# A change to a kernel

A Trainium2 kernel in Tile for eight cores. Each change is traced through the code before it is run; then its result is given, and at the end why.

## The inputs

From the reference program:

~~~python
kernel_name = 'mk_xattn_ffn_d1_seqx_r8_4cc2b4'
~~~

The reference program's inputs, by name, type and shape, before any split over the cores:

~~~text
x: bfloat16 [64, 128, 128]
ctx_1024: bfloat16 [64, 77, 128]
L0_xattn_W_ih: bfloat16 [512, 256]
L0_xattn_W_hh: bfloat16 [512, 128]
L0_xattn_b_ih: bfloat16 [512]
L0_xattn_b_hh: bfloat16 [512]
L0_xattn_Wq: bfloat16 [128, 128]
L0_xattn_Wout: bfloat16 [128, 256]
L0_xattn_b_out: bfloat16 [128]
L0_ffn_gate_w: bfloat16 [8, 128]
L0_ffn_gate_b: bfloat16 [8]
L0_ffn_expert_w: bfloat16 [8, 128, 128]
L0_ffn_expert_b: bfloat16 [8, 128]
~~~

## The kernel

This version passes the check below.

~~~python
from concourse import bass, mybir
from concourse.libnrt import PhysicalAddress, get_dma_mask_from_physical, ultra_logical_to_physical_nc
from concourse.masks import make_identity
BF = mybir.dt.bfloat16
F32 = mybir.dt.float32
I32 = mybir.dt.int32
U32 = mybir.dt.uint32
AF = mybir.ActivationFunctionType
OP = mybir.AluOpType
AX = mybir.AxisListType
ET = mybir.EngineType
NCORE = 8
B = 8
T = 128
D = 128
S = 77
NE = 8
NS = 2
NB = B // NS
NK = 4
HT = T // 2
IBLK = 42
RB = 7
GIDX = (1, 0, 2, 3)
SCORE_LIMIT = 64.0
PERIOD = 2574
LAG = 1470
OFF = dict(PA=0, AF=198, AI=279, DA=402, DS=602, DM=603, A2=811, DH=1003, PK=1225, PW=1334,
           AE=1504, PZ=1732, DR=1931, DSC=2148, A4=2345)
def input_shard_spec():
    r = ("core_a", "core_b", "hbm")
    return {"x": (r, None, None), "ctx_1024": (r, None, None)}
def kernel(tc, ins, outs):
    nc = tc.nc
    x, ctx = ins["x"], ins["ctx_1024"]
    wih, whh = ins["L0_xattn_W_ih"], ins["L0_xattn_W_hh"]
    bih, bhh = ins["L0_xattn_b_ih"], ins["L0_xattn_b_hh"]
    wq, wout, bout = ins["L0_xattn_Wq"], ins["L0_xattn_Wout"], ins["L0_xattn_b_out"]
    gw, gb = ins["L0_ffn_gate_w"], ins["L0_ffn_gate_b"]
    ew, eb = ins["L0_ffn_expert_w"], ins["L0_ffn_expert_b"]
    out = outs[0]
    with tc.sbuf_pool(name="const", bufs=1) as cp:
        x_tok = cp.tile([128, NK, 2, D], BF, name="x_tok")
        ctx_tok = cp.tile([S, B, D], BF, name="ctx_tok")
        wih_n = cp.tile([128, 4, 256], BF, name="wih_n")
        whh_n = cp.tile([128, 4, 128], BF, name="whh_n")
        wq_n = cp.tile([128, 128], BF, name="wq_n")
        wout_n = cp.tile([128, 256], BF, name="wout_n")
        brow = cp.tile([128, 4, 128], BF, name="brow")
        bo_bc = cp.tile([S, 128], BF, name="bo_bc")
        ew_n = cp.tile([128, NE, 128], BF, name="ew_n")
        ebT = cp.tile([128, NE], BF, name="ebT")
        ew_z = cp.tile([128, NE, 128], BF, name="ew_z")
        gw_n = cp.tile([NE, 128], BF, name="gw_n")
        gb_bc = cp.tile([B, NE], BF, name="gb_bc")
        warm = cp.tile([128, 1], F32, name="warm")
        xr = x.rearrange("(k h) (t w) d -> h t k (w d)", h=2, w=2)
        xv = x_tok[:].rearrange("p k w d -> p k (w d)")
        nc.sync.dma_start(out=xv[0:64], in_=xr[0])
        nc.scalar.dma_start(out=xv[64:128], in_=xr[1])
        nc.sync.dma_start(out=wih_n[:], in_=wih.rearrange("(g p) k -> p g k", p=128))
        nc.scalar.dma_start(out=ctx_tok[:], in_=ctx.rearrange("b s c -> s b c"))
        order = tc.manual_schedule(engines={ET.PE, ET.DVE, ET.Pool, ET.Activation})
        order.__enter__()
        nc.gpsimd.memset(brow[:], 0.0)
        nc.sync.dma_start(out=wq_n[:], in_=wq[:, :])
        nc.sync.dma_start(out=wout_n[:], in_=wout[:, :])
        nc.sync.dma_start(out=brow[0:1, :, :], in_=bih.rearrange("(o g n) -> o g n", o=1, g=4))
        nc.sync.dma_start(out=brow[1:2, :, :], in_=bhh.rearrange("(o g n) -> o g n", o=1, g=4))
        nc.sync.dma_start(out=whh_n[:], in_=whh.rearrange("(g p) k -> p g k", p=128))
        nc.sync.dma_start(out=bo_bc[:], in_=bout.rearrange("(o n) -> o n", o=1).to_broadcast((S, 128)))
        nc.sync.dma_start(out=ew_n[:], in_=ew.rearrange("e o d -> o e d"))
        nc.sync.dma_start(out=gw_n[:], in_=gw[:, :])
        nc.sync.dma_start(out=gb_bc[:], in_=gb.rearrange("(o n) -> o n", o=1).to_broadcast((B, NE)))
        nc.sync.dma_start(out=ebT[:], in_=eb.rearrange("e o -> o e"))
        busy = cp.tile([128, 512], BF, name="busy")
        nc.vector.memset(busy[:], 0.0)
        nc.vector.memset(warm[:], 0.0)
        nc.scalar.activation(warm[:], warm[:], AF.Exp)
        ident = cp.tile([128, 128], BF, name="ident")
        make_identity(nc, ident[:])
        ones_w = cp.tile([128, IBLK * NB], BF, name="ones_w")
        nc.vector.memset(ones_w[:], 0.0)
        nc.vector.memset(ones_w[0:2, :], 1.0)
        ones = cp.tile([128, 128], BF, name="ones")
        nc.vector.memset(ones[:], 1.0)
        KT = cp.tile([128, B, 128], BF, name="KT")
        nc.gpsimd.memset(KT[:, :, S:], 0.0)
        V = cp.tile([128, B, 128], BF, name="V")
        nc.gpsimd.memset(V[64:128], 0.0)
        zones = cp.tile([128, 128], BF, name="zones")
        nc.vector.memset(zones[:], 0.0)
        nc.vector.memset(zones[:S, :], 1.0)
        half = cp.tile([128, B], F32, name="half")
        nc.vector.memset(half[:], -0.5)
        TT = [cp.tile([128, 12 * NB + 8], F32, name=f"TT{s}") for s in range(NS)]
        RZ = [cp.tile([128, NB, 2], F32, name=f"RZ{s}") for s in range(NS)]
        d1 = [TT[s][:, 0:4 * NB] for s in range(NS)]
        d0 = [TT[s][:, 4 * NB:8 * NB] for s in range(NS)]
        for s in range(NS):
            nc.gpsimd.memset(TT[s][:], 0.0)
            nc.gpsimd.memset(RZ[s][:], 0.0)
            v1 = d1[s].rearrange("p (j q) -> p j q", q=4)
            v0 = d0[s].rearrange("p (j q) -> p j q", q=4)
            nc.gpsimd.memset(v1[:, :, 1], 1.0)
            nc.gpsimd.memset(v0[:, :, 1], 1.0)
            nc.gpsimd.memset(v0[:, :, 3], 0.5)
        xT = cp.tile([128, B, T], BF, name="xT")
        wx = cp.tile([128, 4, 128], BF, name="wx")
        wa = cp.tile([128, 4, 128], BF, name="wa")
        wh = cp.tile([128, 4, 128], BF, name="wh")
        woc = cp.tile([128, 128], BF, name="woc")
        woh = cp.tile([128, 128], BF, name="woh")
        ctxT = cp.tile([128, B, S], BF, name="ctxT")
        ewT = cp.tile([128, NE, 128], BF, name="ewT")
        gwT = cp.tile([128, NE], F32, name="gwT")
        attnT = cp.tile([128, NK, 2, 2, HT], BF, name="attnT")
        unsafe = cp.tile([1, 1], I32, name="unsafe")
        def ln_stats(src, tag, mid=None):
            st = cp.tile([128, B, 6], F32, name="st" + tag)
            mv = cp.tile([128, B, 2], F32, name="mv" + tag)
            ve = cp.tile([128, B], F32, name="ve" + tag)
            rs = cp.tile([128, B], F32, name="rs" + tag)
            for q in range(2):
                js = range(4 * q, 4 * q + 4)
                cs = slice(4 * q, 4 * q + 4)
                for j in js:
                    nc.vector.bn_stats(out=st[:, j, :], in_=src(j))
                for j in js:
                    nc.vector.bn_aggr(out=mv[:, j, :], in_=st[:, j, :])
                nc.vector.tensor_scalar_add(ve[:, cs], mv[:, cs, 1], 1e-5)
                nc.gpsimd.tensor_tensor(out=rs[:, cs], in0=ve[:, cs], in1=half[:, cs], op=OP.pow)
                if mid and q == 0:
                    mid()
            return mv, rs
        x3 = x_tok[:].rearrange("p k w d -> p (k w) d")
        gpool_cm = tc.psum_pool(name="gp", bufs=1)
        gpool = gpool_cm.__enter__()
        if True:
            GF = [gpool.tile([128, T, NB], F32, name=f"GF{s}") for s in range(NS)]
            GB = [gpool.tile([128, 512], F32, name=f"GI{s}") for s in range(NS)]
            GI = [GB[s][:, 0:IBLK * 3 * NB].rearrange("p (c k b) -> p c k b", k=3, b=NB) for s in range(NS)]
            xp = [GF[s][:].rearrange("p t b -> p (t b)").rearrange("p (j d) -> p j d", d=D) for s in range(NS)]
            def mm(o, l, r, start=False):
                return nc.tensor.matmul(o, l, r, start=start, stop=True, skip_group_check=True)
            def xs(s, t0, n):
                return xT[:, s * NB:(s + 1) * NB, t0:t0 + n].rearrange("p b t -> p t b")
            def refill(s, g, q):
                k = q % 3
                t0 = g * RB
                c0 = t0 % IBLK
                n = min(RB, T - t0)
                dst = GI[s][:, c0:c0 + n, k, :]
                if q < 3:
                    mm(dst, wx[:, GIDX[1 + k], :], xs(s, t0, n), start=(g + q == 0))
                else:
                    mm(dst, brow[:, GIDX[1 + k], :], ones_w[:, 0:n * NB])
            def fill_f(s, q, part):
                dst = GF[s][:, 32 * q:32 * q + 32, :]
                if part == 0:
                    mm(dst, wx[:, 1, :], xs(s, 32 * q, 32), start=(q == 0))
                else:
                    mm(dst, brow[:, 1, :], ones_w[:, 0:128])
            with tc.psum_pool(name="pp", bufs=1) as pp:
                pd = pp.tile([128, 512], F32, name="tx")
                for _ in range(9):
                    nc.tensor.matmul(pd[:], busy[:, 0:128], busy[:])
                xh = cp.tile([128, B, D], BF, name="xh")
                mv1, rs1 = ln_stats(lambda j: x3[:, j, :], "a", lambda: nc.vector.tensor_scalar_mul(wih_n[:, 2, :], wih_n[:, 2, :], 2.0))
                pw_ = pp.tile([128, 8, 128], BF, name="tw")
                for g in (0, 1, 3, 2):
                    nc.tensor.transpose(pw_[:, g, :], wih_n[:, g, 0:128], ident[:])
                for g in range(2):
                    nc.tensor.transpose(pw_[:, 4 + g, :], wout_n[:, 128 * g:128 * g + 128], ident[:])
                pc = []
                for h in range(2):
                    p = pp.tile([128, 4, 128], BF, name=f"tc{h}")
                    for i in range(4):
                        nc.tensor.transpose(p[:, i, :S], ctx_tok[:, 4 * h + i, :], ident[:S, :S])
                    pc.append(p)
                nc.scalar.copy(ctxT[:, 0:4, :], pc[0][:, :, :S])
                nc.scalar.copy(wx[:], pw_[:, 0:4, :])
                nc.scalar.copy(ctxT[:, 4:8, :], pc[1][:, :, :S])
                nc.scalar.mul(brow[0:2, 2, :], brow[0:2, 2, :], 2.0)
                def norm_x(s):
                    for j in range(4 * s, 4 * s + 4):
                        nc.vector.tensor_scalar(out=xh[:, j, :], in0=x3[:, j, :], scalar1=mv1[:, j, 0:1],
                                                scalar2=rs1[:, j:j + 1], op0=OP.subtract, op1=OP.mult)
                def norm_t(s):
                    p = pp.tile([128, 4, 128], BF, name="tx")
                    for i in range(4):
                        nc.tensor.transpose(p[:, i, :], xh[:, 4 * s + i, :], ident[:])
                    nc.scalar.copy(xT[:, 4 * s:4 * s + 4, :].rearrange("p (k h) (t w) -> p k w h t", h=2, w=2),
                                   p[:].rearrange("p (k w) (h t) -> p k w h t", k=2, h=2))
                def fill(s):
                    fill_f(s, 0, 0)
                    fill_f(s, 0, 1)
                    for g in range(2):
                        for q in range(6):
                            refill(s, g, q)
                def kmat(h):
                    pk = pp.tile([128, 4, S], F32, name=f"tc{h}")
                    nc.tensor.matmul(pk[:], wq_n[:], ctxT[:, 4 * h:4 * h + 4, :])
                    nc.scalar.mul(KT[:, 4 * h:4 * h + 4, :S], pk[:], 0.5)
                def vmat(h):
                    pv = pp.tile([S, 4, 128], F32, name=f"tc{h}")
                    for i in range(4):
                        nc.tensor.matmul(pv[:, i, :], ctxT[:, 4 * h + i, :], woc[:], start=(i == 0), stop=True, skip_group_check=True)
                    nc.vector.tensor_tensor(out=V[:S, 4 * h:4 * h + 4, :], in0=pv[:], in1=bo_bc[:].unsqueeze(1).to_broadcast((S, 4, 128)), op=OP.add)
                def warmer(n, name):
                    for _ in range(n):
                        nc.tensor.matmul(pp.tile([128, 512], F32, name=name)[:], busy[:, 0:128], busy[:])
                kmat(0)
                norm_x(0)
                norm_t(0)
                nc.vector.tensor_copy(woc[:], pw_[:, 4, :])
                nc.vector.tensor_scalar_mul(whh_n[:, 2, :], whh_n[:, 2, :], 2.0)
                nc.vector.tensor_scalar_mul(woh[:], pw_[:, 5, :], 0.5)
                norm_x(1)
                kmat(1)
                p = pp.tile([128, 8, 128], BF, name="tw")
                for g in range(4):
                    nc.tensor.transpose(p[:, g, :], whh_n[:, g, :], ident[:])
                for g in range(4):
                    nc.tensor.transpose(p[:, 4 + g, :], wih_n[:, g, 128:256], ident[:])
                nc.scalar.mul(wh[:], p[:, 0:4, :], 0.5)
                vmat(0)
                fill(0)
                norm_t(1)
                vmat(1)
                nc.scalar.copy(wa[:], p[:, 4:8, :])
                fill(1)
                rr = cp.tile([128, B, 2, 2], BF, name="rr")
                rm = cp.tile([128, B, 2, 2], BF, name="rm")
                ones8 = cp.tile([B, 128], F32, name="ones8")
                id8 = cp.tile([B, B], F32, name="id8")
                xb = cp.tile([128, B, D], BF, name="xb")
                x2T = cp.tile([128, B, 2, 128], BF, name="x2T")
                nc.gpsimd.memset(rr[:], 0.0)
                nc.gpsimd.memset(rm[:], 0.0)
                nc.gpsimd.memset(ones8[:], 1.0)
                nc.gpsimd.tensor_copy(id8[:], ident[:B, :B])
                nc.gpsimd.memset(x2T[:], 0.0)
                nc.gpsimd.memset(xb[:], 1.0)
                kneg = cp.tile([128, B, S], BF, name="kneg")
                kabs = cp.tile([128, B, S], BF, name="kabs")
                nc.gpsimd.tensor_scalar(out=kneg[:], in0=KT[:, :, :S], scalar1=-1.0, scalar2=0.0, op0=OP.mult, op1=OP.max)
                nc.gpsimd.tensor_scalar(out=kabs[:], in0=KT[:, :, :S], scalar1=0.0, scalar2=None, op0=OP.max)
                nc.gpsimd.tensor_add(kabs[:], kabs[:], kneg[:])
                nc.gpsimd.tensor_tensor(out=ew_z[:], in0=ew_n[:], in1=ew_n[:, :, 0:1].to_broadcast((128, NE, 128)), op=OP.subtract)
                nc.gpsimd.tensor_copy(ew_z[:, :, 0:1], ebT[:].unsqueeze(2))
                order.__exit__(None, None, None)
            with tc.psum_pool(name="sp", bufs=1) as sp:
                P = 4 * NB + 2
                TF = [cp.tile([128, NB], F32, name=f"TF{s}") for s in range(NS)]
                H = [cp.tile([128, NB], BF, name=f"H{s}") for s in range(NS)]
                EX = [cp.tile([128, NB], BF, name=f"E{s}") for s in range(NS)]
                SB = [sp.tile([128, 8, NB], F32, name=f"SB{s}") for s in range(NS)]
                UX = [sp.tile([128, 64], F32, name=f"UB{s}") for s in range(NS)]
                UB = [UX[s][:, 0:4 * NB].rearrange("p (a b) -> p a b", a=4) for s in range(NS)]
                igo = [TT[s][:, 0:3 * P].rearrange("p (g w) -> p g w", g=3)[:, :, 0:4 * NB].rearrange("p g (j q) -> p g j q", q=4)[:, :, :, 0] for s in range(NS)]
                to = [TT[s][:, 2 * P:2 * P + 4 * NB].rearrange("p (j q) -> p j q", q=4)[:, :, 0] for s in range(NS)]
                aslot = [d1[s].rearrange("p (j q) -> p j q", q=4)[:, :, 2] for s in range(NS)]
                cflat = [SB[s][:, 4:8, :].rearrange("p a b -> p (a b)") for s in range(NS)]
                cst = [cflat[s].rearrange("p (j q) -> p j q", q=4)[:, :, 3] for s in range(NS)]
                ug = [UB[s][:, 0:2, :].rearrange("p a b -> p (a b)") for s in range(NS)]
                uv = [ug[s].rearrange("p (j q) -> p j q", q=2) for s in range(NS)]
                yf = [UB[s][:, 2:4, :].rearrange("p a b -> p (a b)") for s in range(NS)]
                yv = [yf[s].rearrange("p (k h q) -> p k h q", q=2, h=2)[:, :, :, 1] for s in range(NS)]
                semA = [tc.alloc_semaphore(f"semA{s}") for s in range(NS)]
                semD = [tc.alloc_semaphore(f"semD{s}") for s in range(NS)]
                semP = [tc.alloc_semaphore(f"semP{s}") for s in range(NS)]
                semC = [tc.alloc_semaphore(f"semC{s}") for s in range(NS)]
                semY = [tc.alloc_semaphore(f"semY{s}") for s in range(NS)]
                cnt = {}
                def inc(ins, sem, key):
                    ins.then_inc(sem, 1)
                    cnt[id(sem)] = cnt.get(id(sem), 0) + 1
                    cnt[key] = cnt[id(sem)]
                def wt(ins, sem, key):
                    return ins.wait_op(sem, cnt[key], "sem-ge")
                def at(j):
                    return attnT[:, j // 2, j % 2, :, :].rearrange("p h t -> p (h t)")
                st2 = cp.tile([128, B, 6], F32, name="st2")
                mv2 = cp.tile([128, B, 2], F32, name="mv2")
                ve2 = cp.tile([128, B], F32, name="ve2")
                rs2 = cp.tile([128, B], F32, name="rs2")
                def stats2(q):
                    js = range(4 * q, 4 * q + 4)
                    ops = [nc.vector.bn_stats(out=st2[:, j, :], in_=xp[j // 4][:, j % 4, :]) for j in js]
                    ops += [nc.vector.bn_aggr(out=mv2[:, j, :], in_=st2[:, j, :]) for j in js]
                    ops.append(nc.vector.tensor_scalar_add(ve2[:, 4 * q:4 * q + 4], mv2[:, 4 * q:4 * q + 4, 1], 1e-5))
                    return ops
                kmx = cp.tile([S, 1], F32, name="kmx")
                kfl = cp.tile([S, 1], BF, name="kfl")
                ks = UX[1][:S, 32:32 + B]
                kc = UX[1][0:1, 48:49]
                GT = 34
                def gi(s, t):
                    return GI[s][:, t % IBLK, :, :]
                def two(ap):
                    return ap.rearrange("p (k h) -> p k h", h=2)
                def stage(name, s, t):
                    h = H[s]
                    A, Dv, Pe = semA[s], semD[s], semP[s]
                    key = (name, s, t)
                    if name == "PA":
                        if t:
                            i3 = gi(s, t)
                            a = attnT[:, 2 * s:2 * s + 2, (t - 1) % 2, :, (t - 1) // 2]
                            i = mm(two(GF[s][:, t, :]), wa[:, 1, :], a)
                            wt(i, A, ("A4", s, t - 1))
                            inc(i, Pe, ("PAF", s, t))
                            for k in range(3):
                                i = mm(two(i3[:, k, :]), wa[:, GIDX[1 + k], :], a)
                            inc(i, Pe, key)
                    elif name == "AF":
                        i = nc.scalar.activation(TF[s][:], GF[s][:, t, :], AF.Tanh, scale=0.5)
                        if t:
                            wt(i, Pe, ("PAF", s, t))
                        inc(i, A, key)
                    elif name == "AI":
                        i = nc.scalar.activation(igo[s], gi(s, t), AF.Tanh, scale=0.5)
                        if t:
                            wt(i, Pe, ("PA", s, t))
                        inc(i, semC[s], key)
                    elif name == "DA":
                        if t:
                            i = nc.vector.scalar_tensor_tensor(out=aslot[s], in0=TF[s][:], scalar=1.0, in1=cst[s], op0=OP.add, op1=OP.mult)
                            wt(i, A, ("AF", s, t))
                        else:
                            i = nc.vector.memset(aslot[s], 0.0)
                        inc(i, semC[s], key)
                    elif name == "DS":
                        i = nc.vector.tensor_tensor_scan(out=cflat[s], data0=d0[s], data1=d1[s], initial=0.0, op0=OP.mult, op1=OP.add)
                        i.wait_op(semC[s], 2 * (t + 1), "sem-ge")
                        inc(i, Dv, key)
                    elif name == "DM":
                        if t + IBLK < T:
                            nc.vector.memset(gi(s, t), 0.0)
                    elif name == "A2":
                        i = nc.scalar.activation(SB[s][:, 2, :], cst[s], AF.Tanh)
                        wt(i, Dv, ("DS", s, t))
                        inc(i, A, key)
                    elif name == "DH":
                        i = nc.vector.scalar_tensor_tensor(out=h[:], in0=to[s], scalar=1.0, in1=SB[s][:, 2, :], op0=OP.add, op1=OP.mult)
                        wt(i, A, ("A2", s, t))
                        inc(i, Dv, key)
                    elif name == "PK":
                        for j in range(NB):
                            i = mm(SB[s][:, 0, j:j + 1], KT[:, s * NB + j, :], h[:, j:j + 1], start=(j == 0))
                            if j == 0:
                                wt(i, Dv, ("DH", s, t))
                        inc(i, Pe, key)
                    elif name == "PW":
                        mm(uv[s][:, :, 1], woh[:], h[:], start=True)
                        if t + 1 < T:
                            i3 = gi(s, t + 1)
                            mm(GF[s][:, t + 1, :], wh[:, 1, :], h[:])
                            for k in range(3):
                                mm(i3[:, k, :], wh[:, GIDX[1 + k], :], h[:])
                    elif name == "AE":
                        i = nc.scalar.activation(EX[s][:], SB[s][:, 0, :], AF.Exp)
                        wt(i, Pe, ("PK", s, t))
                        inc(i, A, key)
                    elif name == "PZ":
                        i = mm(SB[s][:, 1, :], zones[:], EX[s][:])
                        wt(i, A, ("AE", s, t))
                        inc(i, Pe, ("PZZ", s, t))
                        if s == 1 and t == GT:
                            for b in range(B):
                                mm(ks[:, b:b + 1], kabs[:, b, :], ones[:, 0:1])
                        elif s == 1 and t == GT + 2:
                            mm(kc, kfl[:], ones[:S, 0:1])
                        for j in range(NB):
                            i = mm(uv[s][:, j, 0:1], V[:, s * NB + j, :], EX[s][:, j:j + 1])
                        inc(i, semY[s], key)
                    elif name == "DR":
                        i = nc.vector.reciprocal(out=RZ[s][:, :, 1], in_=SB[s][:, 1, :])
                        wt(i, Pe, ("PZZ", s, t))
                        inc(i, semY[s], key)
                    elif name == "DSC":
                        if s == 1 and t == GT:
                            nc.vector.reduce_max(out=kmx[:], in_=ks, axis=AX.X).wait_op(semY[s], 2 * (t + 1), "sem-ge")
                        elif s == 1 and t == GT + 1:
                            nc.vector.tensor_scalar(out=kfl[:], in0=kmx[:], scalar1=SCORE_LIMIT / 2, scalar2=None, op0=OP.is_gt)
                        elif s == 1 and t == GT + 2:
                            nc.vector.tensor_scalar(out=unsafe[:], in0=kc, scalar1=0.5, scalar2=None, op0=OP.is_gt).wait_op(semY[s], 2 * (t + 1), "sem-ge").then_inc(semG, 1)
                        i = nc.vector.tensor_tensor_scan(out=yf[s], data0=RZ[s][:].rearrange("p a b -> p (a b)"), data1=ug[s],
                                                         initial=0.0, op0=OP.mult, op1=OP.add)
                        i.wait_op(semY[s], 2 * (t + 1), "sem-ge")
                        inc(i, Dv, key)
                    elif name == "A4":
                        i = nc.scalar.activation(attnT[:, 2 * s:2 * s + 2, t % 2, :, t // 2], yv[s], AF.Tanh)
                        wt(i, Dv, ("DSC", s, t))
                        inc(i, A, key)
                ev = []
                for t in range(T):
                    for s in range(NS):
                        for k, o in OFF.items():
                            ev.append((t * PERIOD + s * LAG + o, k, s, t))
                for s in range(NS):
                    early = [("FI", (s, g), q) for g in range(2, IBLK // RB) for q in range(6)]
                    early += [("FF", (s, q), part) for q in range(1, 4) for part in range(2)]
                    for n, e in enumerate(early):
                        ev.append(((1 + n) * PERIOD + s * LAG + 1600,) + e)
                    for g in range(IBLK // RB, (T + RB - 1) // RB):
                        for q in range(6):
                            ev.append(((g * RB - IBLK + RB + 2 + q) * PERIOD + s * LAG + 1600, "FI", (s, g), q))
                last = (T - 1) * PERIOD
                ev.append((last + 1900, "X0", 0, 0))
                ev.append((last + LAG + 1300, "XA", 0, 0))
                ev.append((last + LAG + 1900, "X0", 1, 0))
                ev.sort(key=lambda e: e[0])
                done = {}
                every_tile = []
                semG = tc.alloc_semaphore("semG")
                with tc.tile_critical(name="recurrence", done=done):
                    for _, k, a_, b_ in ev:
                        if k == "FI":
                            refill(a_[0], a_[1], b_)
                        elif k == "FF":
                            fill_f(a_[0], a_[1], b_)
                        elif k == "X0":
                            inc(mm(xp[a_], ident[:], x_tok[:, 2 * a_:2 * a_ + 2, :, :], start=True), semP[1], ("X0", a_))
                        elif k == "XA":
                            for j in range(4):
                                i = mm(xp[0][:, j, :], at(j), ident[:])
                                if j == 0:
                                    wt(i, semA[0], ("A4", 0, T - 1))
                            inc(i, semP[0], ("XA", 0))
                        else:
                            stage(k, a_, b_)
                    for s in range(NS):
                        every_tile += [attnT, TT[s], TF[s], EX[s], SB[s], UX[s], GF[s], H[s], RZ[s], GB[s]]
                    done[(semG, 1)] = [unsafe]
                    done[(semP[1], cnt[id(semP[1])])] = [GF[1], x_tok, ident]
                    every_tile += [kmx, kfl, KT, zones, wa, xT, wx, brow, ones_w, wh, woh, V, kabs, ones]
                    done[(semA[1], cnt[id(semA[1])])] = every_tile
        redo = nc.values_load(unsafe[0:1, 0:1], min_val=0, max_val=1)
        with tc.If(redo > 0):
            with tc.psum_pool(name="rp", bufs=1) as rp:
                hs = cp.tile([128, B], BF, name="hs")
                ats = cp.tile([128, B], BF, name="ats")
                cs = cp.tile([128, B], F32, name="cs")
                identf = cp.tile([128, 128], F32, name="identf")
                nc.vector.tensor_copy(identf[:], ident[:])
                nc.vector.memset(hs[:], 0.0)
                nc.vector.memset(ats[:], 0.0)
                nc.vector.memset(cs[:], 0.0)
                tg = cp.tile([128, 4, B], F32, name="tg")
                p1 = cp.tile([128, B], F32, name="p1")
                p2 = cp.tile([128, B], F32, name="p2")
                tcs = cp.tile([128, B], F32, name="tcs")
                scs = cp.tile([128, B], F32, name="scs")
                nm = cp.tile([B, 1], F32, name="nm")
                exs = cp.tile([B, S], F32, name="exs")
                zs = cp.tile([B, 1], F32, name="zs")
                rzs = cp.tile([B, 1], F32, name="rzs")
                als = cp.tile([B, 128], BF, name="als")
                alT = cp.tile([128, B], BF, name="alT")
                nc.vector.memset(als[:], 0.0)
                with tc.For_i(0, HT) as t2:
                    for w in range(2):
                        xt = cp.tile([128, B, 1], BF, name="xts")
                        nc.vector.tensor_copy(xt[:], xT[:].rearrange("p b (t w) -> p b t w", w=2)[:, :, bass.ds(t2, 1), w])
                        gp = rp.tile([128, 4, B], F32, name="rgp")
                        for k in range(4):
                            o = gp[:, k, :]
                            nc.tensor.matmul(o, wx[:, k, :], xt[:, :, 0], start=(k == 0), stop=False, skip_group_check=True)
                            nc.tensor.matmul(o, brow[:, k, :], ones_w[:, 0:B], start=False, stop=False, skip_group_check=True)
                            nc.tensor.matmul(o, wh[:, k, :], hs[:], start=False, stop=False, skip_group_check=True)
                            nc.tensor.matmul(o, wa[:, k, :], ats[:], start=False, stop=True, skip_group_check=True)
                        nc.scalar.activation(tg[:], gp[:], AF.Tanh, scale=0.5)
                        nc.vector.scalar_tensor_tensor(out=p1[:], in0=tg[:, 1, :], scalar=1.0, in1=cs[:], op0=OP.add, op1=OP.mult)
                        nc.vector.scalar_tensor_tensor(out=p2[:], in0=tg[:, 0, :], scalar=1.0, in1=tg[:, 2, :], op0=OP.add, op1=OP.mult)
                        nc.vector.tensor_add(p1[:], p1[:], p2[:])
                        nc.vector.tensor_scalar_mul(cs[:], p1[:], 0.5)
                        nc.scalar.activation(tcs[:], cs[:], AF.Tanh)
                        nc.vector.scalar_tensor_tensor(out=hs[:], in0=tg[:, 3, :], scalar=1.0, in1=tcs[:], op0=OP.add, op1=OP.mult)
                        sy = rp.tile([128, 2, B], F32, name="scp")
                        scp = sy[:, 0, :]
                        for b in range(B):
                            nc.tensor.matmul(scp[:, b:b + 1], KT[:, b, :], hs[:, b:b + 1], start=(b == 0), stop=True, skip_group_check=True)
                        nc.vector.tensor_copy(scs[:], scp)
                        sct = rp.tile([B, 128], F32, name="sct")
                        nc.tensor.transpose(sct[:], scs[:], identf[:])
                        nc.vector.reduce_max(out=nm[:], in_=sct[:, 0:S], axis=AX.X)
                        nc.vector.tensor_scalar_mul(nm[:], nm[:], -1.0)
                        nc.scalar.activation(exs[:], sct[:, 0:S], AF.Exp, bias=nm[:, 0:1])
                        nc.vector.reduce_sum(out=zs[:], in_=exs[:], axis=AX.X)
                        nc.vector.reciprocal(out=rzs[:], in_=zs[:])
                        nc.vector.tensor_scalar_mul(als[:, 0:S], exs[:], rzs[:, 0:1])
                        alp = rp.tile([128, B], BF, name="alp")
                        nc.tensor.transpose(alp[:], als[:], ident[:B, :B])
                        nc.vector.tensor_copy(alT[:], alp[:])
                        yps = sy[:, 1, :]
                        nc.tensor.matmul(yps, woh[:], hs[:], start=True, stop=False, skip_group_check=True)
                        for b in range(B):
                            nc.tensor.matmul(yps[:, b:b + 1], V[:, b, :], alT[:, b:b + 1], start=False, stop=True, skip_group_check=True)
                        nc.scalar.activation(ats[:], yps, AF.Tanh)
                        nc.scalar.copy(attnT[:, :, w, :, bass.ds(t2, 1)], ats[:].rearrange("p (k h o) -> p k h o", h=2, o=1))
                mm(xp[0], ident[:], x_tok[:, 0:2, :, :], start=True)
                for j in range(4):
                    mm(xp[0][:, j, :], at(j), ident[:])
        with tc.psum_pool(name="fp", bufs=1) as fp:
            atok = cp.tile([128, B, D], BF, name="atok")
            nc.scalar.activation(warm[:], attnT[:, 3, 1, 1, HT - 1:HT], AF.Gelu)
            def xj(j):
                return xp[j // 4][:, j % 4, :]
            tail = tc.manual_schedule(engines={ET.DVE, ET.PE, ET.Activation})
            tail.__enter__()
            stats2(0)
            nc.gpsimd.tensor_tensor(out=rs2[:, 0:4], in0=ve2[:, 0:4], in1=half[:, 0:4], op=OP.pow)
            for j in range(4, B):
                mm(xj(j), at(j), ident[:])
            stats2(1)
            nc.gpsimd.tensor_tensor(out=rs2[:, 4:8], in0=ve2[:, 4:8], in1=half[:, 4:8], op=OP.pow)
            for q in range(2):
                p = fp.tile([128, 5, 128], BF, name=f"ft{q}")
                for i in range(4):
                    nc.tensor.transpose(p[:, i, :], at(4 * q + i), ident[:])
                if q == 0:
                    nc.tensor.transpose(p[:, 4, :NE], gw_n[:, :], ident[:NE, :NE])
                nc.scalar.copy(atok[:, 4 * q:4 * q + 4, :], p[:, 0:4, :])
                if q == 0:
                    nc.scalar.mul(gwT[:], p[:, 4, :NE], 1.0 / T)
            te = fp.tile([128, 8, 128], BF, name="ft2")
            for e in range(NE):
                nc.tensor.transpose(te[:, e, :], ew_z[:, e, :], ident[:])
            nc.scalar.copy(ewT[:], te[:])
            def warmer(n):
                p = fp.tile([128, 512], F32, name="ft0")
                for _ in range(n):
                    nc.tensor.matmul(p[:], busy[:, 0:128], busy[:])
            warmer(5)
            nmr = cp.tile([128, B], F32, name="nmr")
            rh = cp.tile([128, B], BF, name="rh")
            nh = cp.tile([128, B], BF, name="nh")
            nc.vector.scalar_tensor_tensor(out=nmr[:], in0=mv2[:, :, 0], scalar=-1.0, in1=rs2[:], op0=OP.mult, op1=OP.mult)
            nc.vector.tensor_copy(rh[:], rs2[:])
            nc.gpsimd.tensor_copy(nh[:], nmr[:])
            for h in range(2):
                pr = slice(64 * h, 64 * h + 64)
                nc.vector.tensor_copy(rr[pr, :, h, 0], rh[pr, :])
                nc.vector.tensor_sub(rr[pr, :, h, 1], rs2[pr, :], rh[pr, :])
                nc.gpsimd.tensor_copy(rm[pr, :, h, 0], nh[pr, :])
                nc.gpsimd.tensor_sub(rm[pr, :, h, 1], nmr[pr, :], nh[pr, :])
            gl = fp.tile([128, 256], F32, name="gl")
            pl = gl[:, 0:16].rearrange("p (k h q) -> p k h q", k=NK, h=2)
            for j in range(B):
                nc.tensor.matmul(pl[:, j // 2, :, :], x3[:, j, :], rr[:, j, :, :], start=(j == 0), stop=False, skip_group_check=True)
                nc.tensor.matmul(pl[:, j // 2, :, :], atok[:, j, :], rr[:, j, :, :], start=False, stop=False, skip_group_check=True)
            for j in range(B):
                nc.tensor.matmul(pl[:, j // 2, :, :], ones[:], rm[:, j, :, :], start=False, stop=True, skip_group_check=True)
            xps = [fp.tile([128, 4, 128], BF, name=f"ft{1 + q}") for q in range(2)]
            def norm2(j):
                if 4 <= j < 7:
                    nc.vector.tensor_scalar(out=xb[:, j, 1:], in0=xj(j)[:, 1:], scalar1=rs2[:, j:j + 1], scalar2=nmr[:, j:j + 1],
                                            op0=OP.mult, op1=OP.add)
                else:
                    nc.scalar.activation(xb[:, j, 1:], xj(j)[:, 1:], AF.Identity, bias=nmr[:, j:j + 1], scale=rs2[:, j:j + 1])
            def turn2(j):
                nc.tensor.transpose(xps[j // 4][:, j % 4, :], xb[:, j, :], ident[:])
            def take2(q):
                for h in range(2):
                    nc.scalar.copy(x2T[:, 4 * q:4 * q + 4, h, 64 * h:64 * h + 64], xps[q][:, :, 64 * h:64 * h + 64])
            for j in (4, 5, 6, 0, 1, 2, 3, 7):
                norm2(j)
            for j in (0, 1, 2):
                turn2(j)
            pooled = cp.tile([128, B], F32, name="pooled")
            nc.vector.reduce_sum(out=pooled[:], in_=gl[:, 0:16].rearrange("p (b q) -> p b q", q=2), axis=AX.X)
            lp = gl[0:B, 32:32 + NE]
            nc.tensor.matmul(lp, pooled[:], gwT[:], start=False, stop=True, skip_group_check=True)
            for j in (3, 4, 5, 6, 7):
                turn2(j)
            take2(0)
            take2(1)
            warmer(1)
            lg = cp.tile([B, NE], F32, name="lg")
            nc.vector.tensor_tensor(out=lg[:], in0=lp, in1=gb_bc[:], op=OP.add)
            top = cp.tile([B, 8], F32, name="top")
            idx = cp.tile([B, 8], U32, name="idx")
            rt = cp.tile([B, 4], F32, name="rt")
            rx = cp.tile([B, B, 4], F32, name="rx")
            sel = cp.tile([1, B, 2], I32, name="sel")
            tied = cp.tile([1, 1], I32, name="tied")
            thd = cp.tile([128, NK], F32, name="thd")
            gt = cp.tile([128, NK, 2], F32, name="gt")
            nc.vector.max(out=top[:], in_=lg[:])
            nc.vector.max_index(out=idx[:], in_max=top[:], in_values=lg[:])
            nc.vector.tensor_tensor(out=rt[:, 2:3], in0=top[:, 2:3], in1=top[:, 1:2], op=OP.is_ge)
            nc.vector.tensor_sub(rt[:, 3:4], top[:, 0:1], top[:, 1:2])
            nc.vector.tensor_copy(rt[:, 0:2], idx[:, 0:2])
            def spread(dst, v, n):
                nc.vector.tensor_tensor(out=dst, in0=id8[:].unsqueeze(2).to_broadcast((B, B, n)),
                                        in1=v.unsqueeze(1).to_broadcast((B, B, n)), op=OP.mult)
            spread(rx[:], rt[:], 4)
            rp_ = gl[:, 64:64 + 4 * B].rearrange("p (b q) -> p b q", q=4)
            nc.tensor.matmul(rp_, ones8[:], rx[:], start=False, stop=True, skip_group_check=True)
            warmer(2)
            nc.vector.tensor_copy(sel[:], rp_[0:1, :, 0:2])
            nc.vector.reduce_max(out=tied[:], in_=rp_[0:1, :, 2], axis=AX.X)
            rk = rp_.rearrange("p (k h) q -> p k h q", h=2)
            for h in range(2):
                pr = slice(64 * h, 64 * h + 64)
                nc.scalar.activation(thd[pr, :], rk[pr, :, h, 3], AF.Tanh, scale=0.5)
            for i in range(2):
                nc.vector.tensor_scalar(out=gt[:, :, i], in0=thd[:], scalar1=0.5 - i, scalar2=0.5, op0=OP.mult, op1=OP.add)
            fin = cp.tile([128, NK, 2, D], BF, name="fin")
            every = [cp.tile([128, NCORE, 2 * D], BF, name=f"every{k}") for k in range(NK)]
            _, picks = nc.values_load_multi_w_load_instructions(sel[:].rearrange("o b i -> o (b i)"), engines=[ET.PE], min_val=0, max_val=NE - 1,
                                                                skip_runtime_bounds_check_because="max_index gives a position below NE")
            yps = {}
            def experts(k):
                yp = GB[k % 2][:].rearrange("p (w i d) -> p w i d", w=2, i=2)
                for h in range(2):
                    for i in range(2):
                        w_ = ewT[:, bass.ds(picks[(2 * k + h) * 2 + i], 1), :]
                        for w in range(2):
                            nc.tensor.matmul(yp[:, w, i, :], x2T[:, 2 * k + w, h, :], w_, start=(w + h + i == 0), stop=(h == 1), skip_group_check=True)
                yps[k] = yp
            experts(0)
            experts(1)
            tail.__exit__(None, None, None)
            t0 = nc.values_load(tied[0:1, 0:1], min_val=0, max_val=1)
            with tc.If(t0 > 0):
                gex = cp.tile([B, NE], F32, name="gex")
                gat = cp.tile([B, NE], F32, name="gat")
                gsum = cp.tile([B, 1], F32, name="gsum")
                gsx = cp.tile([B, B, NE], F32, name="gsx")
                gab = cp.tile([128, NK, NE], F32, name="gab")
                nc.vector.tensor_tensor(out=gex[:], in0=lg[:], in1=top[:, 0:1].to_broadcast((B, NE)), op=OP.subtract)
                nc.scalar.activation(gex[:], gex[:], AF.Tanh, scale=0.5)
                nc.vector.tensor_scalar(out=gat[:], in0=gex[:], scalar1=-1.0, scalar2=1.0, op0=OP.mult, op1=OP.add)
                nc.vector.reciprocal(out=gat[:], in_=gat[:])
                nc.vector.scalar_tensor_tensor(out=gex[:], in0=gex[:], scalar=1.0, in1=gat[:], op0=OP.add, op1=OP.mult)
                nc.vector.tensor_tensor(out=gat[:], in0=lg[:], in1=top[:, 1:2].to_broadcast((B, NE)), op=OP.is_ge)
                nc.vector.tensor_mul(gat[:], gat[:], gex[:])
                nc.vector.reduce_sum(out=gsum[:], in_=gat[:], axis=AX.X)
                nc.vector.reciprocal(out=gsum[:], in_=gsum[:])
                nc.vector.tensor_scalar_mul(gat[:], gat[:], gsum[:, 0:1])
                spread(gsx[:], gat[:], NE)
                gp_ = gl[:, 128:128 + B * NE].rearrange("p (k h e) -> p k h e", k=NK, h=2)
                nc.tensor.matmul(gl[:, 128:128 + B * NE], ones8[:], gsx[:], start=False, stop=True, skip_group_check=True)
                for h in range(2):
                    pr = slice(64 * h, 64 * h + 64)
                    nc.vector.tensor_copy(gab[pr], gp_[pr, :, h, :])
                nc.vector.memset(gt[:], 0.0)
                for j in range(B):
                    for e0 in (0, 4):
                        yd = fp.tile([128, 4, 128], F32, name="ft0")
                        nc.tensor.matmul(yd[:], x2T[:, j, 0, :], ewT[:, e0:e0 + 4, :], start=True, stop=False)
                        nc.tensor.matmul(yd[:], x2T[:, j, 1, :], ewT[:, e0:e0 + 4, :], start=False, stop=True)
                        yg = cp.tile([128, 4, 128], F32, name="ygd")
                        nc.scalar.activation(yg[:], yd[:], AF.Gelu)
                        for e in range(4):
                            nc.vector.scalar_tensor_tensor(out=xj(j), in0=yg[:, e, :], scalar=gab[:, j // 2, e0 + e:e0 + e + 1],
                                                           in1=xj(j), op0=OP.mult, op1=OP.add)
            for k in range(NK):
                if k > 1:
                    experts(k)
                yp = yps[k]
                if k == 0:
                    tail = tc.manual_schedule(engines={ET.DVE, ET.PE})
                    tail.__enter__()
                yg = cp.tile([128, 2, 2, 128], F32, name=f"yg{k}")
                yu = cp.tile([128, 2, 128], F32, name=f"yu{k}")
                xk = xp[k // 2][:, 2 * (k % 2):2 * (k % 2) + 2, :]
                nc.scalar.activation(yg[:], yp, AF.Gelu)
                nc.vector.scalar_tensor_tensor(out=yu[:], in0=yg[:, :, 0, :], scalar=gt[:, k, 0:1], in1=xk, op0=OP.mult, op1=OP.add)
                nc.vector.scalar_tensor_tensor(out=fin[:, k, :, :], in0=yg[:, :, 1, :], scalar=gt[:, k, 1:2], in1=yu[:], op0=OP.mult, op1=OP.add)
            tail.__exit__(None, None, None)
            ov = out[:, :, :].flatten().rearrange("(r k p f) -> k p r f", r=NCORE, k=NK, p=128)
            with tc.collective(replica_groups=[list(range(8))], shared_outs=[e[:] for e in every], sems=NK) as cc:
                for arm in tc.SwitchCoreId([ET.Pool, ET.SP, ET.Activation], n=512):
                    rank = arm.logical % NCORE
                    phys = [8 * arm.pa.host_device_id + ultra_logical_to_physical_nc(arm.node_id_4, arm.pa.host_device_id, r) for r in range(NCORE)]
                    root = PhysicalAddress.from_phys(phys[0], node_id=arm.pa.node_id)
                    assert root.to_logical() == arm.logical - rank and phys[rank] == arm.pa.phys
                    if rank:
                        mask = get_dma_mask_from_physical(arm.pa.phys, root.phys)
                        for k in range(NK):
                            cc.remote_dma(every[k][:, rank, :], fin[:, k, :, :].rearrange("p w d -> p (w d)"), remote_sem=cc.sems[k],
                                          pid=root.pnc, routing_id=root.rid, dma_engine_mask=mask)
                    else:
                        cc.wait_entry_barrier(synchronizes=[e[:] for e in every])
                        for k in range(NK):
                            nc.sync.dma_start(out=ov[k][:, 0], in_=fin[:, k, :, :].rearrange("p w d -> p (w d)"))
                        for k in range(NK):
                            total = 0
                            for r in range(1, NCORE):
                                total += bin(get_dma_mask_from_physical(phys[r], root.phys)).count("1")
                            cc.wait_inc(cc.sems[k], total, acquire=[every[k][:]])
                            nc.scalar.dma_start(out=ov[k][:, 1:], in_=every[k][:, 1:])
        gpool_cm.__exit__(None, None, None)
~~~

## The check

Each version is built for the chip and then run in the instruction-level simulator with its race detector on. The run must end, and the outputs must be finite and agree with the reference within bounds. A version can fail by a data race, a semaphore race, a deadlock, NaN or inf, wrong values, a read of memory that it has not written, or a refusal by the build. The simulator fills memory that was never written with NaN and refuses most reads of bytes that still belong to an earlier tile. Tile gives a tile its slot at its first write; tiles of one tag take their slots in the order in which the code first writes them, while other ready work may be reordered; a deadlock over slots is found when the kernel is built.

## Change 1, to the kernel above

~~~diff
--- before.py
+++ after.py
@@ -23,10 +23,11 @@
 RB = 7
 GIDX = (1, 0, 2, 3)
 SCORE_LIMIT = 64.0
-PERIOD = 2574
-LAG = 1470
-OFF = dict(PA=0, AF=198, AI=279, DA=402, DS=602, DM=603, A2=811, DH=1003, PK=1225, PW=1334,
-           AE=1504, PZ=1732, DR=1931, DSC=2148, A4=2345)
+PERIOD = 2622
+LAG = 300
+FILL = (1490, 1640)
+OFF = dict(PA=0, AF=200, AI=281, DA=406, DS=606, A2=823, DH=1014, DM=1090, PK=1263, PW=1371,
+           AE=1542, PZ=1797, DR=1949, DSC=2166, A4=2367)
 def input_shard_spec():
     r = ("core_a", "core_b", "hbm")
     return {"x": (r, None, None), "ctx_1024": (r, None, None)}
@@ -403,14 +404,14 @@
                     early = [("FI", (s, g), q) for g in range(2, IBLK // RB) for q in range(6)]
                     early += [("FF", (s, q), part) for q in range(1, 4) for part in range(2)]
                     for n, e in enumerate(early):
-                        ev.append(((1 + n) * PERIOD + s * LAG + 1600,) + e)
+                        ev.append(((1 + n) * PERIOD + s * LAG + FILL[s],) + e)
                     for g in range(IBLK // RB, (T + RB - 1) // RB):
                         for q in range(6):
-                            ev.append(((g * RB - IBLK + RB + 2 + q) * PERIOD + s * LAG + 1600, "FI", (s, g), q))
+                            ev.append(((g * RB - IBLK + RB + 2 + q) * PERIOD + s * LAG + FILL[s], "FI", (s, g), q))
                 last = (T - 1) * PERIOD
-                ev.append((last + 1900, "X0", 0, 0))
-                ev.append((last + LAG + 1300, "XA", 0, 0))
-                ev.append((last + LAG + 1900, "X0", 1, 0))
+                ev.append((last + 1950, "X0", 0, 0))
+                ev.append((last + 2700, "XA", 0, 0))
+                ev.append((last + LAG + 1950, "X0", 1, 0))
                 ev.sort(key=lambda e: e[0])
                 done = {}
                 every_tile = []
~~~

### Trace

1. The hunks in order.
   - Constants: `PERIOD` 2574 to 2622, `LAG` 1470 to 300, new `FILL`, new offsets. `DM` moves from just after `DS` to after `DH`. This touches the emission order on PE, ACT and DVE, the banks `GF`, `GB`, `SB`, `UX`, and the semaphores semA/D/P/C/Y.
   - Fills: `FI`/`FF` use `FILL[s]`. PE writes `GB[s]` and `GF[s]`.
   - Tail: `X0` of stream 0 moves to last+1950, `XA` to last+2700, and `X0` of stream 1 to last+LAG+1950. These touch `GF[0]`, `GF[1]`, semP and the `done` table.

2. Order inside one period (stream 0, then stream 1 at +300).
   - PE: PA0 0, PA1 300, PK0 1263, PW0 1371, FI0 1490, PK1 1563, PW1 1671, PZ0 1797, FI1 1940, PZ1 2097.
   - ACT: AF0 200, AI0 281, AF1 500, AI1 581, A2_0 823, A2_1 1123, AE0 1542, AE1 1842, A4_0 2367, A4_1 2667.
   - DVE: DA0 406, DS0 606, DA1 706, DS1 906, DH0 1014, DM0 1090, DH1 1314, DM1 1390, DR0 1949, DSC0 2166, DR1 2249, DSC1 2466.
   - A4_1 of step t (2667) falls between PA0 (2622) and AF0 (2822) of step t+1.

3. Can this order deadlock or miss a key? Every wait's producer has an earlier time than its consumer: A4 2367 before PA 2622, PAF 0 before AF 200, DH 1014 before PK 1263, PZ 1797 before DSC 2166. For `XA`, `cnt[("A4",0,T-1)]` is set at last+2367, before last+2700. All waits point back along one sorted list, so there is no cycle and no KeyError.

4. Shared counters. `semC[s]` is raised by AI (ACT) and DA (DVE), and DS waits for 2(t+1). DA(t+1) follows DS(t) on DVE. AI(t+1) needs PA(t+1), which needs A4(t), which needs DSC(t). Neither can supply the other's missing count: 2 at t=0, 70 at t=34, 256 at t=127. `semY` has the same form with PZ and DR. `X0` of both streams raises semP[1], but PE is the only producer and counts follow emission order. At the end, PK1 (1563), X0 stream 0 (1950), PZZ1 (2097) and X0 stream 1 (2250) are counted in that order. These close.

5. Fills. Group 2 of stream 0 runs in periods 1 to 6 for steps 14 to 20. The early GF fill for columns 32 to 63 runs in periods 25 and 26, before PW(31). Group 6 (steps 42 to 48, slots 0 to 6) runs at periods 9 to 14; DM cleared slot 6 at period 6. A later PA wait on A4 covers that memset, since A4 waits on a DSC queued after it. The bytes close.

6. `DM` after `DH`: `nc.vector.memset(gi(s, t), 0.0)` writes bank `GB[s]` and carries no increment. Formerly DM stood before DH on DVE, so PK's wait on `("DH", s, t)` also covered DM before PW wrote `GB[s]`. Now DH's increment fires with DM still ahead of the queue.
   - At t=0, stream 0: PE waits for DH0, runs PK0, then PW0 executes `mm(i3[:, k, :], wh[...], h[:])` into slot 1 of `GB[0]`, while DM0 writes slot 0 of the same bank. The next increment on DVE that covers DM0 is DH1 on semD[1]. PE waits for that only at PK1, after PW0 and FI0.
   - At t=34 the pair is slots 34 and 35. For t=86 and above no DM is emitted (86+42=128).
   - The bytes are disjoint. The Trainium skill's PSUM page says that two engines on one bank and quadrant collide whatever the address, and that guarding must be by bank. The planned spacing (1090 against 1371) leaves a gap in time, but nothing enforces it. This is an unordered bank pair, and whether it is reported depends on how the detector treats banks.

7. Is `XA` still covered at the end of the critical section? The `done` table has only semG, semP[1] at its last count, and semA[1] at its last count. XA raises semP[0], which appears in no `done` key.
   - Before: XA at last+2770, PZ1 at last+1470+1732=3202, A4_1 at 3815. A4_1 waits DSC1, which waits semY, raised by PZ1. Matmuls complete in program order (the skill's TensorE page), so A4_1 implied XA complete. X0 of stream 1 at 3370 also followed XA.
   - Now: PZ1 at 2097, X0 of stream 1 at 2250, A4_1 at 2667, XA at 2700. XA is the last PE instruction, behind both counts. A4_1's chain is PZ1, DR1, DSC1, none of which follows XA. The last count of semP[1] is X0 of stream 1, also before XA.

8. Who meets XA's bytes? `mm(xp[0][:, j, :], at(j), ident[:])` writes `GF[0]`; `done` states that `GF[0]` is finished at semA[1]. After the redo block, `stats2(0)` on DVE runs `bn_stats(... in_=xp[j // 4][:, j % 4, :])` for j 0 to 3, exactly those columns. By planned times, A4_1 starts about 300 after A4_0, while XA waits for A4_0 and then runs four matmuls. The two end near each other, and the order is not enforced.

9. Does the redo block order them? Under `tc.If(redo > 0)` there is `mm(xp[0], ident[:], ...)` on PE, so DVE depends on a tracked PE writer of `GF[0]`. When the branch is not taken, that matmul does not run. How the builder raises the PE count on the skipped path is not printed. The PSUM page states that a sequencer-only increment is not a completion signal for a prior matmul, so a branch-path increment would not by itself prove XA done. `redo` itself comes from `unsafe`, signalled at t=36, long before XA. No printed line waits for XA's semP[0] increment.

10. Remaining places. X0 of stream 0 at 1950 overwrites `GF[0]` after AF0 of the last step, ordered through DA, DS, DH, PK. X0 of stream 1 is ordered likewise. `UX[s]` is cleared by PW's start only after A4 of the previous step, through PA's wait. `SB[s]` is handed along by PK, AE, PZZ, DR. At t=34 and 36 the `ks` and `kc` columns of `UX[1]` are written by PE before PZ's increment and read behind the semY wait. No new allocation or operand appears, so space and legality are unchanged.

11. Weighing: two orderings were lost. DM against PW and FI in bank `GB[s]` is met from t=0. XA's write of `GF[0]` against the DVE read in `stats2(0)` is met at the end and concerns the same bytes. Both are unordered accesses, so the forecast is a race report. The remaining chance of passing is that only byte overlap is checked and the skipped branch happens to order PE against DVE.

Verdict before the run: it fails with a data race (chance of passing: 17 in 100).

### Result

The version failed with a data race.

~~~text
concourse.bass_interp.WorkerRaceCondition: Worker process crashed during simulation: 1 (exit code 1), 2 (exit code 1), 3 (exit code 1), 4 (exit code 1), 5 (exit code 1), 6 (exit code 1), 7 (exit code 1), 8 (exit code 1)
Worker 1 raised bass_rust.PsumBankConflict: PSUM bank conflict (core 0): PE WRITE(GI0_181) and the earlier DVE WRITE(GI0_181) both use PSUM bank 2, partitions 0-31, and nothing orders them: the earlier instruction is DVE instruction #46 and engine PE is only synchronized with DVE instructions through #45. Two engines may not access one 2048-byte PSUM bank within the same 32-partition quadrant at the same time, reads included and whether or not their bytes overlap (here partitions 0-127 on DVE and 0-127 on PE): the bank is one single-ported RAM per partition and the hardware does not arbitrate. [cut]
Prior Instruction I-375 : DVE Memset out=[dt.float32@GI0_181_set:[[512, 128], [1, 12]]] mode=Const constant=0  layer=timed_kernel
Current Instruction I-384 :  PE Matmult out=[dt.float32@GI0_181_set+12:[[512, 128], [1, 4]]] in=[dt.bfloat16@H0_349_set:[[4, 128], [1, 4]], dt.bfloat16@wh_168_set:[[512, 128], [1, 128]]] start_tensor_calc=False stop_tensor_calc=True tile_size=(128, 128) tile_position=(0, 0)  layer=timed_kernel
Prior Instruction Traceback:
File "kernel.py", line 434, in kernel
stage(k, a_, b_)
File "kernel.py", line 341, in stage
nc.vector.memset(gi(s, t), 0.0)
~~~

## Trying a fix

Step 6 found it: the message's DVE instruction #46 is DM's memset on `GI0_181`, PE covers only #45, and the matmul is PW's. `DM` must precede `DH`. Steps 7 and 8 name the same slip at `XA`: no `done` count covers its write of `GF[0]`.

~~~diff
--- before.py
+++ after.py
@@ -27,5 +27,5 @@
 LAG = 300
 FILL = (1490, 1640)
-OFF = dict(PA=0, AF=200, AI=281, DA=406, DS=606, A2=823, DH=1014, DM=1090, PK=1263, PW=1371,
+OFF = dict(PA=0, AF=200, AI=281, DA=406, DS=606, DM=607, A2=823, DH=1014, PK=1263, PW=1371,
            AE=1542, PZ=1797, DR=1949, DSC=2166, A4=2367)
 def input_shard_spec():
@@ -437,4 +437,5 @@
                     done[(semG, 1)] = [unsafe]
                     done[(semP[1], cnt[id(semP[1])])] = [GF[1], x_tok, ident]
+                    done[(semP[0], cnt[id(semP[0])])] = [GF[0], attnT, ident]
                     every_tile += [kmx, kfl, KT, zones, wa, xT, wx, brow, ones_w, wh, woh, V, kabs, ones]
                     done[(semA[1], cnt[id(semA[1])])] = every_tile
~~~

DM follows DS, whose semC wait covers AI, and precedes DH, whose semD count PK awaits before PW and the fills. XA raises semP[0] last, so the new key covers its write of GF[0] and its reads. GF[1] already stands under two keys, so repeating tiles should be legal. No count or space changes. A second fault hidden behind the first bank conflict is the remaining risk; steps 4, 5 and 10 speak against one. Chance of passing: 88 in 100.

The patched version passed the check.

The run confirms the patched version in the simulator; it was not run on a chip. Moving `DM` cures the reported fault and gives up only its new place behind `DH`. "`DM` must precede `DH`" is too strong: an increment on the memset, awaited before `PW`, would order the pair too. The added `done` line for `XA` follows from the code, but no run tested it alone.

## Why change 1 failed

The deciding rule is the bank rule, stated both by the message and by the Trainium skill's PSUM page: disjoint bytes do not excuse two engines in one bank and quadrant. Before the change, `DM=603` stood ahead of `DH=1003`, so `PK`'s wait covered the memset too. On a chip a real overlap would raise a collision error; the plan leaves 281 between the two, so whether they overlap is unclear (not run).

The trace in hindsight. Step 6 decided it. It has one false detail: at t = 0, "after PW0 and FI0". The early fills sit at `(1 + n) * PERIOD`, so no fill exists in period 0; the first is at 2622 + 1490 = 4112. Step 11's "PW and FI ... met from t=0" repeats it.

The result settles step 6's doubt: banks are checked even with disjoint bytes.

Steps 7 to 9 argue a second fault, `XA` uncovered by `done`. The failing run stopped before it, and the patched version closes it in the same try, so no run showed whether it would be reported. Step 9 rested on the builder's unprinted skipped-branch path.

To carry over. When reordered offsets move an instruction that raises no semaphore, find which later increment on its engine now covers it and whether the other engine waits for that before touching the same PSUM bank and quadrant, even at other bytes.
